# Re-staged FP4 feed-forward pipeline across all five phases of a batch, with LayerNorm statistics one batch further ahead, and a three-piece vector-side decay in the second attention

A Trainium2 kernel in raw Bass, reviewed for correctness before it was run.

## The reference

~~~python
import numpy as np
import jax
import jax.numpy as jnp
def _softmax(x, axis=-1):
    return jax.nn.softmax(x, axis=axis)
def _gelu(x):
    return jax.nn.gelu(x, approximate=True)
def _silu(x):
    return jax.nn.silu(x)
def _sigmoid(x):
    return jax.nn.sigmoid(x)
def _layernorm(x, axis=-1, eps=1e-05):
    m = jnp.mean(x, axis=axis, keepdims=True)
    v = jnp.var(x, axis=axis, keepdims=True)
    return (x - m) / jnp.sqrt(v + eps)
def _scatter_add(tgt, idx, src, axis=0):
    return tgt.at[idx].add(src)
def _segment_sum(src, seg, n):
    return jax.ops.segment_sum(src, seg, n)
kernel_name = 'mk_macaron_d2_jaxref_r8_4c7148'
def setup_inputs(seed: int=0):
    np.random.seed(seed)
    _w = jnp.asarray
    def _L0_attn_setup():
        import jax, jax.numpy as jnp
        import numpy as np
        B, L, D = (2, 256, 128)
        H, HD = (16, 64)
        LD = 32
        key = jax.random.key(seed)
        ks = jax.random.split(key, 6)
        s = lambda fan_in: 1.0 / np.sqrt(fan_in)
        x_bld = jax.random.normal(ks[0], (B, L, D), dtype=jnp.float32)
        Wq = jax.random.normal(ks[1], (D, H, HD), dtype=jnp.float32) * s(D)
        Wkv_down = jax.random.normal(ks[2], (D, LD), dtype=jnp.float32) * s(D)
        Wk_up = jax.random.normal(ks[3], (LD, H, HD), dtype=jnp.float32) * s(LD)
        Wv_up = jax.random.normal(ks[4], (LD, H, HD), dtype=jnp.float32) * s(LD)
        Wout = jax.random.normal(ks[5], (H, HD, D), dtype=jnp.float32) * s(H * HD)
        return {'x_bld': x_bld, 'Wq': Wq, 'Wkv_down': Wkv_down, 'Wk_up': Wk_up, 'Wv_up': Wv_up, 'Wout': Wout}
    _L0_attn_in = _L0_attn_setup()
    def _L0_ffn_setup():
        import jax, jax.numpy as jnp
        import numpy as np
        HIDDEN = 128
        INTER = 512
        key = jax.random.key(seed)
        k1, k2, k3, k4, k5 = jax.random.split(key, 5)
        hidden_states = jax.random.normal(k1, (4, 256, HIDDEN), dtype=jnp.float32)
        W1 = jax.random.normal(k2, (HIDDEN, INTER), dtype=jnp.float32) * (1.0 / np.sqrt(HIDDEN))
        b1 = jax.random.normal(k3, (INTER,), dtype=jnp.float32) * 0.02
        W2 = jax.random.normal(k4, (INTER, HIDDEN), dtype=jnp.float32) * (1.0 / np.sqrt(INTER))
        b2 = jax.random.normal(k5, (HIDDEN,), dtype=jnp.float32) * 0.02
        return {'hidden_states': hidden_states, 'W1': W1, 'b1': b1, 'W2': W2, 'b2': b2}
    _L0_ffn_in = _L0_ffn_setup()
    def _L1_attn_setup():
        import jax, jax.numpy as jnp
        import numpy as np
        import math
        N_HEAD = 16
        HEAD_QKV = 128
        WM_DECAY_LENGTH = 256
        WM_DECAY_RATE = 1.0
        WM_ECHOIC = 16
        def decay_weight_matrix(n):
            dl = WM_DECAY_LENGTH - WM_ECHOIC + 1
            nums = jnp.linspace(0.0, 1.0, dl)
            decay_values = 1.0 - jnp.power(nums, 1.0 / (np.e * WM_DECAY_RATE))
            decay_values = jnp.concatenate([jnp.ones(WM_ECHOIC - 1), decay_values])
            decay_values = decay_values[:n]
            idx = jnp.arange(n)[:, None] - jnp.arange(n)[None, :]
            mat = decay_values[jnp.clip(idx, 0, n - 1)]
            return jnp.tril(mat).astype(jnp.float32)
        key = jax.random.key(seed)
        k1, k2, k3 = jax.random.split(key, 3)
        B, T, C = (2, 256, 128)
        x = jax.random.normal(k1, (B, T, C), dtype=jnp.float32)
        W_attn = jax.random.normal(k2, (C, 3 * HEAD_QKV), dtype=jnp.float32) * (1.0 / math.sqrt(C))
        W_proj = jax.random.normal(k3, (HEAD_QKV, C), dtype=jnp.float32) * (1.0 / math.sqrt(HEAD_QKV))
        return {'x': x, 'W_attn': W_attn, 'W_proj': W_proj}
    _L1_attn_in = _L1_attn_setup()
    def _L1_ffn_setup():
        import jax, jax.numpy as jnp
        import numpy as np
        BLOCK = 16
        _GRID = jnp.array([0.0, 0.5, 1.0, 1.5, 2.0, 3.0, 4.0, 6.0], dtype=jnp.float32)
        _MID = jnp.array([0.25, 0.75, 1.25, 1.75, 2.5, 3.5, 5.0], dtype=jnp.float32)
        def fp4_quant_dequant(x):
            shape = x.shape
            xb = x.reshape(shape[:-1] + (shape[-1] // BLOCK, BLOCK))
            scale = jnp.max(jnp.abs(xb), axis=-1, keepdims=True) / 6.0
            scale = jnp.maximum(scale, jnp.float32(1e-12))
            xn = xb / scale
            idx = jnp.searchsorted(_MID, jnp.abs(xn))
            q = _GRID[idx] * jnp.sign(xn) * scale
            return q.reshape(shape)
        def fp4_linear(x, w):
            xq = fp4_quant_dequant(x)
            wq = fp4_quant_dequant(w)
            return jnp.einsum('bsk,nk->bsn', xq, wq)
        key = jax.random.key(seed)
        k1, k2, k3, k4 = jax.random.split(key, 4)
        H, I = (128, 352)
        x = jax.random.normal(k1, (4, 512, H), dtype=jnp.float32)
        w_gate = jax.random.normal(k2, (I, H), dtype=jnp.float32) * 0.02
        w_up = jax.random.normal(k3, (I, H), dtype=jnp.float32) * 0.02
        w_down = jax.random.normal(k4, (H, I), dtype=jnp.float32) * 0.02
        return {'x': x, 'w_gate': w_gate, 'w_up': w_up, 'w_down': w_down}
    _L1_ffn_in = _L1_ffn_setup()
    _d = {'L0_attn_x_bld': _L0_attn_in['x_bld'], 'L0_attn_Wq': _L0_attn_in['Wq'], 'L0_attn_Wkv_down': _L0_attn_in['Wkv_down'], 'L0_attn_Wk_up': _L0_attn_in['Wk_up'], 'L0_attn_Wv_up': _L0_attn_in['Wv_up'], 'L0_attn_Wout': _L0_attn_in['Wout'], 'L0_ffn_W1': _L0_ffn_in['W1'], 'L0_ffn_b1': _L0_ffn_in['b1'], 'L0_ffn_W2': _L0_ffn_in['W2'], 'L0_ffn_b2': _L0_ffn_in['b2'], 'L1_attn_W_attn': _L1_attn_in['W_attn'], 'L1_attn_W_proj': _L1_attn_in['W_proj'], 'L1_ffn_w_gate': _L1_ffn_in['w_gate'], 'L1_ffn_w_up': _L1_ffn_in['w_up'], 'L1_ffn_w_down': _L1_ffn_in['w_down']}
    _x0 = _d['L0_attn_x_bld']
    _d['L0_attn_x_bld'] = jax.random.normal(jax.random.fold_in(jax.random.key(seed), 1), (8, 512, 128), dtype=_x0.dtype)
    del _x0
    return _d
def reference(L0_attn_x_bld, L0_attn_Wq, L0_attn_Wkv_down, L0_attn_Wk_up, L0_attn_Wv_up, L0_attn_Wout, L0_ffn_W1, L0_ffn_b1, L0_ffn_W2, L0_ffn_b2, L1_attn_W_attn, L1_attn_W_proj, L1_ffn_w_gate, L1_ffn_w_up, L1_ffn_w_down):
    def _L0_attn_ref(x_bld, Wq, Wkv_down, Wk_up, Wv_up, Wout):
        import jax, jax.numpy as jnp
        import numpy as np
        B, L, D = (2, 256, 128)
        H, HD = (16, 64)
        LD = 32
        q_blhd = jnp.einsum('bld,dhk->blhk', x_bld, Wq)
        latent_bll = jnp.einsum('bld,dc->blc', x_bld, Wkv_down)
        k_blhd = jnp.einsum('blc,chk->blhk', latent_bll, Wk_up)
        v_blhd = jnp.einsum('blc,chk->blhk', latent_bll, Wv_up)
        attn = jnp.einsum('bqhd,bkhd->bhqk', q_blhd, k_blhd) / jnp.sqrt(jnp.asarray(HD, dtype=x_bld.dtype))
        l = x_bld.shape[1]
        mask = (jnp.arange(l)[None, :] <= jnp.arange(l)[:, None])[None, None]
        neg_inf = jnp.finfo(attn.dtype).min
        attn = jax.nn.softmax(jnp.where(mask, attn, neg_inf), axis=-1)
        y_blhd = jnp.einsum('bhqk,bkhd->bqhd', attn, v_blhd)
        return jnp.einsum('bqhd,hdo->bqo', y_blhd, Wout)
    def _L0_ffn_ref(hidden_states, W1, b1, W2, b2):
        import jax, jax.numpy as jnp
        import numpy as np
        HIDDEN = 128
        INTER = 512
        h = jax.nn.relu(jnp.einsum('bsh,hi->bsi', hidden_states, W1) + b1)
        return jnp.einsum('bsi,ih->bsh', h, W2) + b2
    def _L1_attn_ref(x, W_attn, W_proj):
        import jax, jax.numpy as jnp
        import numpy as np
        import math
        N_HEAD = 16
        HEAD_QKV = 128
        WM_DECAY_LENGTH = 256
        WM_DECAY_RATE = 1.0
        WM_ECHOIC = 16
        def decay_weight_matrix(n):
            dl = WM_DECAY_LENGTH - WM_ECHOIC + 1
            nums = jnp.linspace(0.0, 1.0, dl)
            decay_values = 1.0 - jnp.power(nums, 1.0 / (np.e * WM_DECAY_RATE))
            decay_values = jnp.concatenate([jnp.ones(WM_ECHOIC - 1), decay_values])
            decay_values = decay_values[:n]
            idx = jnp.arange(n)[:, None] - jnp.arange(n)[None, :]
            mat = decay_values[jnp.clip(idx, 0, n - 1)]
            return jnp.tril(mat).astype(jnp.float32)
        B, T, C = x.shape
        hd = HEAD_QKV // N_HEAD
        qkv = x @ W_attn
        q, k, v = jnp.split(qkv, 3, axis=-1)
        q = q.reshape(B, T, N_HEAD, hd).transpose(0, 2, 1, 3)
        k = k.reshape(B, T, N_HEAD, hd).transpose(0, 2, 1, 3)
        v = v.reshape(B, T, N_HEAD, hd).transpose(0, 2, 1, 3)
        att = jnp.einsum('bhqd,bhkd->bhqk', q, k) * (1.0 / math.sqrt(hd))
        causal = jnp.tril(jnp.ones((T, T), dtype=bool))
        att = jnp.where(causal, att, -jnp.inf)
        att = jax.nn.softmax(att, axis=-1)
        att = att * decay_weight_matrix(T)
        y = jnp.einsum('bhqk,bhkd->bhqd', att, v)
        y = y.transpose(0, 2, 1, 3).reshape(B, T, HEAD_QKV)
        return y @ W_proj
    def _L1_ffn_ref(x, w_gate, w_up, w_down):
        import jax, jax.numpy as jnp
        import numpy as np
        BLOCK = 16
        _GRID = jnp.array([0.0, 0.5, 1.0, 1.5, 2.0, 3.0, 4.0, 6.0], dtype=jnp.float32)
        _MID = jnp.array([0.25, 0.75, 1.25, 1.75, 2.5, 3.5, 5.0], dtype=jnp.float32)
        def fp4_quant_dequant(x):
            shape = x.shape
            xb = x.reshape(shape[:-1] + (shape[-1] // BLOCK, BLOCK))
            scale = jnp.max(jnp.abs(xb), axis=-1, keepdims=True) / 6.0
            scale = jnp.maximum(scale, jnp.float32(1e-12))
            xn = xb / scale
            idx = jnp.searchsorted(_MID, jnp.abs(xn))
            q = _GRID[idx] * jnp.sign(xn) * scale
            return q.reshape(shape)
        def fp4_linear(x, w):
            xq = fp4_quant_dequant(x)
            wq = fp4_quant_dequant(w)
            return jnp.einsum('bsk,nk->bsn', xq, wq)
        gate = fp4_linear(x, w_gate)
        y = fp4_linear(x, w_up)
        h = jax.nn.silu(gate) * y
        return fp4_linear(h, w_down)
    x = L0_attn_x_bld
    x = x + 0.5 * _L0_ffn_ref(_layernorm(x, axis=-1), L0_ffn_W1, L0_ffn_b1, L0_ffn_W2, L0_ffn_b2)
    x = x + _L0_attn_ref(_layernorm(x, axis=-1), L0_attn_Wq, L0_attn_Wkv_down, L0_attn_Wk_up, L0_attn_Wv_up, L0_attn_Wout)
    x = x + 0.5 * _L0_ffn_ref(_layernorm(x, axis=-1), L0_ffn_W1, L0_ffn_b1, L0_ffn_W2, L0_ffn_b2)
    x = x + 0.5 * _L1_ffn_ref(_layernorm(x, axis=-1), L1_ffn_w_gate, L1_ffn_w_up, L1_ffn_w_down)
    x = x + _L1_attn_ref(_layernorm(x, axis=-1), L1_attn_W_attn, L1_attn_W_proj)
    x = x + 0.5 * _L1_ffn_ref(_layernorm(x, axis=-1), L1_ffn_w_gate, L1_ffn_w_up, L1_ffn_w_down)
    return x
_drawn_inputs = setup_inputs
def setup_inputs(seed=0):
    import zlib
    import numpy as np
    out = dict(_drawn_inputs(seed))
    spreads = {}
    factors = {'L0_ffn_b1': 4.997,
     'L0_ffn_b2': 3.195,
     'L1_ffn_w_gate': 7.394,
     'L1_ffn_w_up': 7.296,
     'L1_ffn_w_down': 7.356}
    for name, (base, spread) in spreads.items():
        noise = np.random.default_rng([zlib.crc32(name.encode()), seed]).standard_normal(out[name].shape)
        drawn = base * np.exp(spread * noise) if base else spread * noise
        out[name] = jnp.asarray(drawn.astype(out[name].dtype))
    for name, factor in factors.items():
        out[name] = (out[name] * factor).astype(out[name].dtype)
    return out
~~~

## The kernel before

This version passed the check below.

Parts that the change does not touch are left out, as marked.

~~~python
from contextlib import ExitStack
import numpy as np
import concourse.bass as bass
from concourse import mybir
F32 = mybir.dt.float32
F32R = mybir.dt.float32r
BF16 = mybir.dt.bfloat16
U32 = mybir.dt.uint32
ALU = mybir.AluOpType
ACT = mybir.ActivationFunctionType
AX = mybir.AxisListType.X
P = 128
B, L, D = 8, 512, 128
T = L // P
INTER = 512
C1 = INTER // P
H = 16
G = 4
NG = H // G
LD, HD = 32, 64
HD2 = 8
FI = 352
FT = (FI + P - 1) // P
FR = FI - (FT - 1) * P
BLK = 16
EPS = 1e-5
NEG = -1e30
ROWS = 96
UNITS = 10
PCOL = (0, 512, 1024, 896)
PW = 1280
DECAYED = ((0, 384), (512, PW))
NAT_PIECES = (((0, 3, 0),), ((0, 0, 0), (0, 2, 128)), ((1, 3, 0),), ((1, 0, 0), (1, 2, 128)),
              ((0, 1, 0), (1, 1, 256)))
MAIN_PIECES = (((0, 0, 0),), ((1, 0, 0),), ((0, 1, 0), (0, 3, 384)), ((1, 1, 0), (1, 3, 384)),
               ((0, 2, 0), (1, 2, 256)))
MAGIC = 1.5 * 2.0 ** 22
SCALE_STEPS = 12
WCOLS = 2 * FT * P + FI
class Buffers:
    pass
class Quant:
    def __init__(self, scale, inv, mg):
        self.scale, self.inv, self.mg = scale, inv, mg
class Neighbours:
    def __init__(self, prev, cur, next):
        self.prev, self.cur, self.next = prev, cur, next
class LayerSems:
    def __init__(self, sem, i):
        self.layer = i
        self.stat = sem(f"l{i}_stat")
        self.aggr = sem(f"l{i}_aggr")
        self.ve = sem(f"l{i}_ve")
        self.rstd = sem(f"l{i}_rstd")
        self.n = sem(f"l{i}_n")
        self.tr = sem(f"l{i}_tr")
        self.nT = sem(f"l{i}_nT")
        self.res = sem(f"l{i}_res")
class MlpSems(LayerSems):
    def __init__(self, sem, i):
# ... lines 61 to 65 left out
class AttentionSems(LayerSems):
    def __init__(self, sem, i):
# ... lines 68 to 93 left out
        self.v = sem(f"l{i}_v")
        self.dc = sem(f"l{i}_dc")
        self.dd = sem(f"l{i}_dd")
        self.ps = sem(f"l{i}_ps")
        self.qst = [sem(f"l{i}_qst{j}") for j in range(2)] if i == 1 else None
# ... lines 99 to 110 left out
def decay_table():
# ... lines 112 to 114 left out
    curve = np.concatenate([np.ones(echoic - 1, np.float32), curve])
    table = np.zeros((P, PW), np.float32)
    for j in range(T):
        dist = np.arange(L - P * j)[None, :] - np.arange(P)[:, None]
        table[:, PCOL[j]:PCOL[j] + L - P * j] = np.where(
            dist >= 0, curve[np.clip(dist, 0, curve.size - 1)], 0)
    return table
FIRST = Neighbours(cur=True, prev=False, next=True)
MID = Neighbours(cur=True, prev=True, next=True)
LAST = Neighbours(cur=True, prev=True, next=False)
DRAIN = Neighbours(cur=False, prev=True, next=False)
def target(kind, b, par, g, lag):
    s = g - lag
    if 0 <= s < NG:
        return (b, par, s) if kind.cur else None
    if s < 0:
        return (b - 1, 1 - par, s + NG) if kind.prev else None
    return (b + 1, 1 - par, s - NG) if kind.next else None
def for_batches(eng, body):
    body(0, 0, FIRST)
    body(1, 1, MID)
    with eng.Fori(1, B // 2 - 1) as i:
        body(i * 2, 0, MID)
        body(i * 2 + 1, 1, MID)
# ... lines 139 to 141 left out
def jobs(kind, g, u, latent):
    found = []
    if kind.next and (g, u) == (2, 0):
        found.append("turn")
    if kind.next and (g, u) == (3, 0) and latent:
        found.append("latent")
    if kind.next and (g, u) == (3, 1 if latent else UNITS - 1):
        found.append("values")
    if u == 2 and target(kind, 0, 0, g, 1):
        found.append("maxima")
    if u == (3 if g == 3 else 5) and target(kind, 0, 0, g, -2) and not latent:
        found.append("keys")
    if kind.prev and g == 3 and 4 <= u < 4 + NG:
        found.append("spread")
    if u == UNITS - 1 and target(kind, 0, 0, g, -2):
        found.append("queries")
    if kind.prev and (g, u) == (3, UNITS - 1):
        found.append("output")
    return found
def wait(eng, sem, count):
    if not (isinstance(count, int) and count <= 0):
        eng.wait_ge(sem, count)
def ln_raw(dve, k, s, b):
    if k.x_ready[s.layer] is not None:
# ... lines 166 to 169 left out
def ln_moments(dve, k, s, b):
# ... lines 171 to 176 left out
    dve.tensor_scalar(k.ve[:, :], k.mv[:, :, 1], EPS, None, ALU.add).then_inc(s.ve, 1)
def ln_stats(dve, k, s, b):
    ln_raw(dve, k, s, b)
    ln_moments(dve, k, s, b)
def ln_rstd(pool, k, s, b):
    pool.wait_ge(s.ve, b + 1)
    pool.tensor_tensor(k.rstd[:, :], k.ve[:, :], k.half_neg[:, :], ALU.pow).then_inc(s.rstd, 1)
def ln_apply(dve, k, s, b, free, tiles=range(T)):
    if tiles[0] == 0:
        dve.wait_ge(s.rstd, b + 1)
        wait(dve, free, b)
    for t in tiles:
        last = dve.tensor_scalar(k.nrm[:, t, :], k.x[:, b, t, :], k.mv[:, t, 0:1],
                                 k.rstd[:, t:t + 1], ALU.subtract, ALU.mult)
    if tiles[-1] == T - 1:
        last.then_inc(s.n, 1)
def ln_start(dve, k, s, before=None):
    ln_stats(dve, k, s, 0)
    if before is not None:
        dve.wait_ge(before.tr, B)
    ln_apply(dve, k, s, 0, s.tr)
def turn_tiles(pe, k, dst, src):
    for t in range(T):
        last = pe.transpose(dst[:, t * P:(t + 1) * P], src[:, t, :], k.ident[:, :])
    return last
def mlp_tensor(pe, k, s):
    def turn(b):
        pe.wait_ge(s.n, b + 1)
        wait(pe, s.nT, b)
        turn_tiles(pe, k, k.bank[4], k.nrm).then_inc(s.tr, 1)
    def body(b, more):
        pe.wait_ge(s.nT, b + 1)
        for c in range(C1):
            wait(pe, s.h, b * C1 + (c - 1))
            pe.matmul(k.bank[c % 2][:, :], k.w1[:, c * P:(c + 1) * P], k.nT[:, :],
                      start=True, stop=True).then_inc(s.hp, 1)
        if more:
            turn(b + 1)
        pe.wait_ge(s.h, b * C1 + C1)
        wait(pe, s.res, b)
# ... lines 217 to 220 left out
        last.then_inc(s.y, 1)
    turn(0)
    body(0, True)
    with pe.Fori(1, B - 1) as b:
        body(b, True)
    body(B - 1, False)
def mlp_scalar(act, k, s):
    def turned(b):
        act.wait_ge(s.tr, b + 1)
        act.activation(k.nT[:, :], k.bank[4][:, :], ACT.Copy).then_inc(s.nT, 1)
    def body(b, more):
        for c in range(C1):
# ... lines 233 to 238 left out
    body(0, True)
    with act.Fori(1, B - 1) as b:
        body(b, True)
    body(B - 1, False)
def mlp_vector(dve, k, s, then, aside=None, stages=0):
    def body(b, more, later):
        if more:
            ln_apply(dve, k, s, b + 1, s.tr)
        if later:
            ln_stats(dve, k, s, b + 2)
        if not more:
            then()
# ... lines 251 to 253 left out
        dve.scalar_tensor_tensor(xs, k.bank[5][:, :], 0.5, xs, ALU.mult, ALU.add).then_inc(s.res, 1)
    ln_stats(dve, k, s, 1)
    for b in range(stages):
        body(b, True, True)
        aside(b)
    with dve.Fori(stages, B - 2) as b:
        body(b, True, True)
    body(B - 2, True, False)
    body(B - 1, False, False)
def mlp_gpsimd(pool, k, s, aside=None):
    def body(b, later):
        if later:
            ln_rstd(pool, k, s, b + 2)
        pool.wait_ge(s.n, b + 1)
        pool.tensor_tensor(k.x[:, b, :, :], k.x[:, b, :, :],
                           k.b2[:, :].unsqueeze(1).to_broadcast([P, T, D]), ALU.add).then_inc(s.xb, 1)
    ln_rstd(pool, k, s, 1)
    if aside is not None:
        aside()
    body(0, True)
    with pool.Fori(1, B - 2) as b:
        body(b, True)
    body(B - 2, False)
    body(B - 1, False)
def att_tensor(pe, k, s, latent):
    pv_lag = 3 if latent else 4
# ... lines 280 to 282 left out
    def spare():
        i = turn_of[0]
        turn_of[0] = 1 - i
        for sem, count in free[i]:
            wait(pe, sem, count)
        return i, k.bank[6 + i]
    def queries(rows, g, j, c0, n):
        if latent:
            return k.stack[0:rows, G * g + j, c0:c0 + n]
        return k.qpair[0:rows, g, c0:c0 + n]
    def keys(rows, par, g, j, c0, n):
# ... lines 294 to 370 left out
    def values(b, par, g, j):
        if j == 0:
# ... lines 373 to 376 left out
            else:
                pe.wait_ge(s.v, b + 1)
                pe.wait_ge(s.dc, NG * b + (g + 1))
                pe.wait_ge(s.dd, NG * b + (g + 1))
        for h in range(G):
            if latent:
# ... lines 383 to 391 left out
    def project(b, par, g, what):
        i, out = spare()
        pe.wait_ge(s.nT, b + 1)
        if latent:
            pe.matmul(out[:, :], k.wqk[:, g, :, :].rearrange("p c j -> p (c j)"), k.nT[:, :],
                      start=True, stop=True).then_inc(s.q, 1)
            free[i] = [(s.qh, NG * b + (g + 1)), (s.ql, NG * b + (g + 1))]
        else:
            w, done, hi, lo = ((k.wq5, s.q, s.qh, s.ql) if what == "queries" else
                               (k.wk5, s.pk, s.kh, s.kl))
            pe.matmul(out[0:ROWS, :], w[:, g, :, :].rearrange("p a c -> p (a c)"), k.nT[:, :],
                      start=True, stop=True).then_inc(done, 1)
            free[i] = [(hi, NG * b + (g + 1)), (lo, NG * b + (g + 1))]
    def turn(b):
        i, out = spare()
        pe.wait_ge(s.n, b + 1)
        turn_tiles(pe, k, out, k.nrm).then_inc(s.tr, 1)
        free[i] = [(s.nT, b + 1)]
    def latent_rows(b):
        i, out = spare()
        pe.wait_ge(s.nT, b + 1)
        pe.matmul(out[0:ROWS, :], k.wkv[:, :, :].rearrange("p a c -> p (a c)"), k.nT[:, :],
                  start=True, stop=True).then_inc(s.pk, 1)
        free[i] = [(s.kh, b + 1), (s.kl, b + 1)]
    def batch_values(b):
        i, out = spare()
        pe.wait_ge(s.nT, b + 1)
        w = LD if latent else D
        for t in range(T):
            last = pe.matmul(out[:, t * w:(t + 1) * w], k.nT[:, t * P:(t + 1) * P],
                             k.wkv[:, 0, :] if latent else k.wv5[:, :], start=True, stop=True)
        last.then_inc(s.vp, 1)
# ... lines 424 to 441 left out
    def body(b, par, kind):
        if kind is FIRST:
            left = [(s.ql, 2)] if latent else [(s.ql, 2), (s.kl, 2)]
        elif isinstance(b, int) and b == 1:
            left = [(s.mr, NG - 1), (s.ql, NG + 2)] if latent else [(s.v, 2), (s.ql, NG + 2)]
        else:
# ... lines 448 to 450 left out
        for g in range(NG):
            lag = [target(kind, b, par, g, n) for n in range(5)]
            ahead = target(kind, b, par, g, -2)
            for u in range(UNITS):
# ... lines 455 to 458 left out
                for job in jobs(kind, g, u, latent):
                    if job == "turn":
                        turn(b + 1)
                    elif job == "latent":
                        latent_rows(b + 1)
# ... lines 464 to 471 left out
                    else:
                        project(*ahead, job)
                if u % 2 == 1 and u < 2 * T:
                    if lag[3] and not latent:
                        sums(*lag[3], u // 2)
                    if lag[pv_lag]:
                        values(*lag[pv_lag], u // 2)
                if latent and u == UNITS - 2 and lag[3]:
                    sums(*lag[3], 0)
                    sums(*lag[3], 1)
    turn(0)
    if latent:
        latent_rows(0)
# ... lines 485 to 489 left out
def att_scalar(act, k, s, latent):
    pv_lag = 3 if latent else 4
    turn_of = [0]
    def spare():
        i = turn_of[0]
        turn_of[0] = 1 - i
        return k.bank[6 + i]
    def maxima(b, par, g):
        bank = spare()
# ... lines 499 to 505 left out
    def exps(b, par, g, u):
        n = 4 * UNITS * b + (UNITS * g + u)
        if u == 0 and latent:
            wait(act, s.ps, 3 * NG * b + 3 * (g - 1))
        elif u == 0:
            wait(act, s.dc, NG * b + (g - 1))
            wait(act, s.dd, NG * b + (g - 1))
        act.wait_ge(s.main, n + 1)
        src = k.bank[2 + u % 2]
# ... lines 515 to 535 left out
    def turned(b):
        bank = spare()
        act.wait_ge(s.tr, b + 1)
        act.activation(k.nT[:, :], bank[:, :], ACT.Copy).then_inc(s.nT, 1)
    def latent_rows(b, par):
        bank = spare()
# ... lines 542 to 552 left out
    def body(b, par, kind):
        turn_of[0] = 0
        for g in range(NG):
            lag = [target(kind, b, par, g, n) for n in range(5)]
            ahead = target(kind, b, par, g, -2)
            for u in range(UNITS):
                if lag[2]:
                    exps(*lag[2], u)
                for job in jobs(kind, g, u, latent):
                    if job == "turn":
                        turned(b + 1)
                    elif job == "latent":
# ... lines 565 to 571 left out
                    else:
                        spare()
                if u == UNITS - 2 and lag[pv_lag]:
                    pb, pp, pg = lag[pv_lag]
                    act.wait_ge(s.pv, NG * pb + (pg + 1))
                    act.activation(k.yT[:, pp, pg, :], k.bank[4][:, :], ACT.Copy).then_inc(s.yt, 1)
            if g == 2 and kind.prev:
                act.wait_ge(s.den, NG * b if latent else b)
                wait(act, s.rd, NG * b - NG)
# ... lines 581 to 589 left out
def att_vector(dve, k, s, latent, then):
    turn_of = [0]
    def spare():
        i = turn_of[0]
        turn_of[0] = 1 - i
        return k.bank[6 + i]
    def top(b, par, g, u):
        n = 4 * UNITS * b + (UNITS * g + u)
# ... lines 598 to 650 left out
        xs = k.x[:, b, :, :].rearrange("p t d -> p (t d)")
        dve.tensor_tensor(xs, bank[:, :], xs, ALU.add).then_inc(s.res, 1)
    def body(b, par, kind):
        def follow(g, u):
            for job in jobs(kind, g, u, latent):
                if job == "latent":
                    latent_rows(b + 1, 1 - par)
                elif job == "spread":
                    normalise(b - 1, 1 - par, u - 4)
                elif job == "output":
                    residual(b - 1)
                elif job in ("queries", "keys"):
                    project(*target(kind, b, par, g, -2), job)
                else:
                    spare()
        turn_of[0] = 0
        for g in range(NG):
            if kind is DRAIN and g == 3:
                then()
            dec = None if latent else target(kind, b, par, g, 3)
            for u in range(UNITS):
                if kind.cur:
                    top(b, par, g, u)
                if u > 0:
                    follow(g, u - 1)
                if g == 3 and kind.prev and u < NG:
                    inverse(b - 1, u)
                if dec and u in (4, 7):
                    decay(dve, k, s, dec, G - 1, G, s.dd, (DECAYED[u == 7],))
                if g == 0 and kind.next and u == 3:
                    ln_raw(dve, k, s, b + 1)
                if g == 0 and kind.next and u == 6:
                    ln_moments(dve, k, s, b + 1)
                if g == 1 and kind.next and u in (3, 6):
                    ln_apply(dve, k, s, b + 1, s.tr, (0, 1) if u == 3 else (2, 3))
            if kind.cur:
                split_top(b, par, g)
            follow(g, UNITS - 1)
    spare()
    if latent:
        latent_rows(0, 0)
    spare()
    for g in (0, 1):
        for job in ("queries",) if latent else ("queries", "keys"):
            project(0, 0, g, job)
    for_batches(dve, body)
def decay(eng, k, s, at, h0, h1, done, pieces):
    b, par, g = at
    if pieces[0] == DECAYED[0]:
        eng.wait_ge(s.ex, 4 * UNITS * b + UNITS * (g + 1))
        wait(eng, s.pv, NG * b + (g - 1))
    for h in range(h0, h1):
        for c0, c1 in pieces:
            last = eng.tensor_tensor(k.pdec[:, g % 2, h, c0:c1], k.probs[:, g % 2, h, c0:c1],
                                     k.decay[:, c0:c1], ALU.mult)
    if pieces[-1] == DECAYED[-1]:
        last.then_inc(done, 1)
def att_gpsimd(pool, k, s, latent):
    def mask_keys(b, par, g):
        if isinstance(b, int) and b == 0:
            pool.wait_ge(k.hmade, 1)
        pool.wait_ge(s.kl, NG * b + (g + 1))
        wait(pool, s.main, 4 * UNITS * b - 4 * UNITS + UNITS * (g + 1))
        pool.tensor_tensor(k.gate_pool[:, g:g + 1], k.half_neg[:, 0:1], k.half_neg[:, 1:2],
                           ALU.mult)
        for j in range(G):
            last = pool.tensor_scalar(k.stack[0:ROWS, G * g + j, :],
                                      k.kst[0:ROWS, g % 2, :].bitcast(F32),
                                      k.hmask[0:ROWS, j:j + 1], 1.0, ALU.mult, ALU.mult)
        last.then_inc(s.kz, 1)
    def sum_tiles(b, par, g):
        n = 3 * NG * b + 3 * g
        p, out = k.probs[:, g % 2, :, :], k.psum[:, g % 2, :, :]
        pool.wait_ge(s.ex, 4 * UNITS * b + UNITS * (g + 1))
        wait(pool, s.den, NG * b + (g - 1))
        pool.tensor_tensor(out, p[:, :, P:L], p[:, :, PCOL[1]:PCOL[1] + 3 * P], ALU.add)\
            .then_inc(s.ps, 1)
        pool.wait_ge(s.ps, n + 1)
        pool.tensor_tensor(out[:, :, P:], out[:, :, P:], p[:, :, PCOL[2]:PCOL[2] + 2 * P], ALU.add)\
            .then_inc(s.ps, 1)
        pool.wait_ge(s.ps, n + 2)
        pool.tensor_tensor(out[:, :, 2 * P:], out[:, :, 2 * P:], p[:, :, PCOL[3]:PCOL[3] + P],
                           ALU.add).then_inc(s.ps, 1)
    def body(b, par, kind):
        for g in range(NG):
            if g == 1 and kind.next:
                ln_rstd(pool, k, s, b + 1)
            if latent:
                at = target(kind, b, par, g, 3)
                if at:
                    sum_tiles(*at)
            else:
                dec = target(kind, b, par, g, 3)
                if dec:
                    decay(pool, k, s, dec, 0, G - 1, s.dc, DECAYED)
                ahead = target(kind, b, par, g, -2)
                if ahead:
                    mask_keys(*ahead)
    if not latent:
        mask_keys(0, 0, 0)
        mask_keys(0, 0, 1)
    for_batches(pool, body)
def att_sync(sp, k, s):
    def project(b, par, g):
        c, heads = 2 * (g % 2), slice(G * g, G * g + G)
        sp.wait_ge(s.qh, NG * b + (g + 1))
        for r in (0, 64):
            sp.dma_start(k.stack[r:r + LD, heads, :].bitcast(F32), k.qpair[:, c, :].bitcast(F32))\
              .then_inc(s.qst[g % 2], 16)
        sp.wait_ge(s.ql, NG * b + (g + 1))
        sp.dma_start(k.stack[32:64, heads, :].bitcast(F32), k.qpair[:, c + 1, :].bitcast(F32))\
          .then_inc(s.qst[g % 2], 16)
    def body(b, par, kind):
        for g in range(NG):
            rows = target(kind, b, par, g, 1)
            if rows:
                rb, _, rg = rows
                sp.wait_ge(s.mr, NG * rb + (rg + 1))
                sp.dma_start(k.stack[ROWS:ROWS + 2, G * rg:G * rg + G, :].bitcast(F32),
                             k.mrow[:, rg % 2, :].bitcast(F32)).then_inc(s.mst[rg % 2], 16)
            ahead = target(kind, b, par, g, -2)
            if ahead:
                project(*ahead)
    project(0, 0, 0)
    project(0, 0, 1)
    for_batches(sp, body)
def unit_of(b, pair, more):
    return 3 * b + 1 + (0 if pair == 0 else 2 if more else 1)
def fp4_tensor(pe, k, s):
    def turn(b, unit):
        pe.wait_ge(s.pq, 3 * unit + 3)
        wait(pe, s.nT, b)
        turn_tiles(pe, k, k.bank[7], k.xq).then_inc(s.tr, 1)
    def gate_up(b, t):
        if t % 2 == 0:
            wait(pe, s.hm, 2 * b + t // 2)
        for i in range(2):
            last = pe.matmul(k.bank[2 * (t % 2) + i][:, 0:FI], k.nT[:, t * P:(t + 1) * P],
                             k.wgu[:, i, :], start=True, stop=True)
        last.then_inc(s.gu, 1)
    def down(b, pair, more, between=None):
        pe.wait_ge(s.pq, 3 * unit_of(b, pair, more) + 3)
        for t in range(2):
            for c in range(FT):
                w = P if c < FT - 1 else FR
                last = pe.transpose(k.bank[4 + t][0:w, c * P:(c + 1) * P],
                                    k.h[:, pair, t, c * P:c * P + w], k.ident[:, :])
            last.then_inc(s.ht, 1)
        if between is not None:
            between()
        for t in range(2):
            n = 2 * pair + t
            pe.wait_ge(s.hT, T * b + (n + 1))
            if n == 0:
                wait(pe, s.res, b)
            for c in range(FT):
                w = P if c < FT - 1 else FR
                last = pe.matmul(k.bank[6][:, n * P:(n + 1) * P], k.hqT[0:w, t, c, :],
                                 k.wdn[0:w, c, :], start=(c == 0), stop=(c == FT - 1))
            last.then_inc(s.dn, 1)
    def body(b, more, first=False):
        pe.wait_ge(s.nT, b + 1)
        for t in (0, 1):
            gate_up(b, t)
        if not first:
            down(b - 1, 1, True)
        for t in (2, 3):
            gate_up(b, t)
        down(b, 0, more)
        if more:
            turn(b + 1, 3 * b + 2)
    turn(0, 0)
    body(0, True, True)
    with pe.Fori(1, B - 1) as b:
        body(b, True)
    body(B - 1, False)
    down(B - 1, 1, False)
def fp4_scalar(act, k, s):
    def turned(b):
        act.wait_ge(s.tr, b + 1)
        act.activation(k.nT[:, :], k.bank[7][:, :], ACT.Copy).then_inc(s.nT, 1)
    def gate(b, t):
        act.wait_ge(s.gu, T * b + (t + 1))
        if t % 2 == 0:
            wait(act, s.hm, 2 * b + t // 2)
        act.activation(k.sg[:, t % 2, :], k.bank[2 * (t % 2)][:, 0:FI], ACT.Silu).then_inc(s.sg, 1)
    def copy_h(b, t):
        bank = k.bank[4 + t % 2]
        act.wait_ge(s.ht, T * b + (t + 1))
        wait(act, s.dn, T * b + (t - 1))
        act.activation(k.hqT[0:FR, t % 2, FT - 1, :], bank[0:FR, (FT - 1) * P:FT * P], ACT.Copy)
        act.activation(k.hqT[:, t % 2, 0:FT - 1, :].rearrange("p c t -> p (c t)"),
                       bank[:, 0:(FT - 1) * P], ACT.Copy).then_inc(s.hT, 1)
    def body(b, more, first=False):
        for t in (0, 1):
            gate(b, t)
        if not first:
            for t in (2, 3):
                copy_h(b - 1, t)
        for t in (2, 3):
            gate(b, t)
        for t in (0, 1):
            copy_h(b, t)
        if more:
            turned(b + 1)
    turned(0)
    body(0, True, True)
    with act.Fori(1, B - 1) as b:
        body(b, True)
    body(B - 1, False)
    for t in (T - 2, T - 1):
        copy_h(B - 1, t)
def fp4_vector(dve, k, s, then=None):
    def quantise(unit, src, xn, q):
        nb = src.shape[1]
        halves = tuple(enumerate((slice(0, nb // 2), slice(nb // 2, nb))))
        n = SCALE_STEPS * unit
        for h, i in halves:
            dve.tensor_reduce(q.scale[:, i], src[:, i, :], AX, ALU.max, apply_absolute_value=True)\
               .then_inc(s.dq, 1)
        for h, i in halves:
            dve.wait_ge(s.dq, n + (h + 1))
            dve.tensor_scalar(q.scale[:, i], q.scale[:, i], 1.0 / 6.0, 1e-12, ALU.mult, ALU.max)\
               .then_inc(s.dq, 1)
        for h, i in halves:
            dve.wait_ge(s.dq, n + (h + 3))
            dve.reciprocal(q.inv[:, i], q.scale[:, i]).then_inc(s.dq, 1)
        for h, i in halves:
            dve.wait_ge(s.dq, n + (h + 5))
            dve.tensor_tensor(xn[:, i, :], src[:, i, :],
                              q.inv[:, i].unsqueeze(2).to_broadcast([P, nb // 2, BLK]), ALU.mult)\
               .then_inc(s.dq, 1)
        for h, i in halves:
            dve.wait_ge(s.dq, n + (h + 7))
            dve.tensor_scalar(q.mg[:, i, :].bitcast(U32), xn[:, i, :].bitcast(U32), 0x7F800000, None,
                              ALU.bitwise_and).then_inc(s.dq, 1)
        for h, i in halves:
            dve.wait_ge(s.dq, n + (h + 9))
            dve.tensor_scalar(q.mg[:, i, :], q.mg[:, i, :], 1.0, MAGIC, ALU.max, ALU.mult)\
               .then_inc(s.dq, 1)
    def tiles(b, pair, more):
        dve.wait_ge(s.sg, T * b + 2 * (pair + 1))
        wait(dve, s.ht, T * b + 2 * (pair - 1))
        for t in range(2):
            last = dve.tensor_tensor(k.h[:, pair, t, :], k.sg[:, t, :],
                                     k.bank[2 * t + 1][:, 0:FI], ALU.mult)
        last.then_inc(s.hm, 1)
        dve.wait_ge(s.hm, 2 * b + (pair + 1))
        h = k.h[:, pair, :, :].rearrange("p t (n c) -> p (t n) c", c=BLK)
        quantise(unit_of(b, pair, more), h, h, k.hquant[pair])
    def norm(b, unit, before):
        dve.wait_ge(s.n, b + 1)
        wait(dve, s.pq, 3 * (before + 1))
        quantise(unit, k.nrm[:, :, :].rearrange("p t (n c) -> p (t n) c", c=BLK), k.xn,
                 k.xquant)
    def residual(b):
        dve.wait_ge(s.dn, T * b + T)
        xs = k.x[:, b, :, :].rearrange("p t d -> p (t d)")
        dve.scalar_tensor_tensor(xs, k.bank[6][:, :], 0.5, xs, ALU.mult, ALU.add).then_inc(s.res, 1)
    def body(b, more, first=False):
        if more:
            ln_stats(dve, k, s, b + 1)
        tiles(b, 0, more)
        if more:
            ln_apply(dve, k, s, b + 1, s.stat)
            norm(b + 1, 3 * b + 2, 0 if first else 3 * b - 1)
        if not first:
            residual(b - 1)
        tiles(b, 1, more)
    norm(0, 0, -1)
    body(0, True, True)
    with dve.Fori(1, B - 1) as b:
        body(b, True)
    body(B - 1, False)
    if then is not None:
        then()
    residual(B - 1)
def fp4_gpsimd(pool, k, s):
    def round_to_grid(unit, xn, q, out):
        n = 3 * unit
        nb = xn.shape[1]
        pool.wait_ge(s.dq, SCALE_STEPS * unit + SCALE_STEPS)
        pool.tensor_tensor(xn, xn, q.mg, ALU.add).then_inc(s.pq, 1)
        pool.wait_ge(s.pq, n + 1)
        pool.tensor_tensor(xn, xn, q.mg, ALU.subtract).then_inc(s.pq, 1)
        pool.wait_ge(s.pq, n + 2)
        pool.tensor_tensor(out, xn, q.scale.unsqueeze(2).to_broadcast([P, nb, BLK]), ALU.mult)\
            .then_inc(s.pq, 1)
    def tiles(b, pair, more):
        h = k.h[:, pair, :, :].rearrange("p t (n c) -> p (t n) c", c=BLK)
        round_to_grid(unit_of(b, pair, more), h, k.hquant[pair], h)
    def norm(b, unit):
        wait(pool, s.tr, b)
        round_to_grid(unit, k.xn, k.xquant,
                      k.xq[:, :, :].rearrange("p t (n c) -> p (t n) c", c=BLK))
    def body(b, more):
        if more:
            ln_rstd(pool, k, s, b + 1)
        tiles(b, 0, more)
        if more:
            norm(b + 1, 3 * b + 2)
        tiles(b, 1, more)
    norm(0, 0)
    body(0, True)
    with pool.Fori(1, B - 1) as b:
        body(b, True)
    body(B - 1, False)
def build(nc, a, layers=6):
    ctx = ExitStack()
    with ctx:
        k = Buffers()
        def sb(name, shape, dt=F32):
            return ctx.enter_context(nc.sbuf_tensor(name, shape, dt))
        def sem(name):
            return ctx.enter_context(nc.semaphore(name))
        k.bank = [ctx.enter_context(nc.psum_tensor(f"bank{i}", [P, 512], F32)) for i in range(8)]
        k.x = sb("x", [P, B, T, D])
        k.ident = sb("ident", [P, P])
        k.ident_b = sb("ident_b", [P, P], BF16)
        k.mask_q = sb("mask_q", [P, L], BF16)
        k.mask_k = sb("mask_k", [P, P], BF16)
        k.half_neg = sb("half_neg", [P, T])
        k.gate_dve = sb("gate_dve", [P, 1 + UNITS])
        k.gate_pool = sb("gate_pool", [P, NG])
        k.w1 = sb("w1", [P, INTER])
        k.w2 = sb("w2", [P, C1, D])
        k.b1 = sb("b1", [P, C1])
        k.b2 = sb("b2", [P, D])
        k.wkv = sb("wkv", [P, 3, LD])
        k.wqk = sb("wqk", [P, NG, LD, G])
        k.wvo = sb("wvo", [P, NG, D])
        k.dsel = sb("dsel", [P, NG, LD])
        k.bsel = sb("bsel", [P, NG, P])
        k.wq5 = sb("wq5", [P, NG, 3, 32])
# ... lines 985 to 989 left out
        k.wdn = sb("wdn", [P, FT, D])
        k.decay = sb("decay", [P, PW])
        k.stats = sb("stats", [P, T, 6])
        k.mv = sb("mv", [P, T, 2])
        k.ve = sb("ve", [P, T])
        k.rstd = sb("rstd", [P, T])
        k.nrm = sb("nrm", [P, T, D])
        k.nT = sb("nT", [P, L])
        k.stack = sb("stack", [ROWS + 2 * G, H, L], F32R)
        k.qpair = sb("qpair", [P, 4, L], F32R)
# ... lines 1000 to 1007 left out
        k.rden = sb("rden", [P, L])
        k.probs = sb("probs", [P, 2, G, PW])
        k.arena = sb("arena", [P, 2 * G * PW])
        k.pdec = k.arena[:, :].rearrange("p (a h c) -> p a h c", a=2, h=G)
        k.psum = k.arena[:, 2048:2048 + 2 * G * 3 * P].rearrange("p (a h c) -> p a h c", a=2, h=G)
        def cutter(flat):
            at = [0]
            def cut(*shape):
                n = int(np.prod(shape))
                v = flat[:, at[0]:at[0] + n]
                at[0] += n
                if len(shape) == 2:
                    return v.rearrange("p (a b) -> p a b", a=shape[0])
                if len(shape) == 3:
                    return v.rearrange("p (a b c) -> p a b c", a=shape[0], b=shape[1])
                return v
            return cut
        cut = cutter(k.arena)
        k.hT = cut(C1, L)
# ... lines 1027 to 1029 left out
        def quant_buffers(n):
            nb = n // BLK
            return Quant(scale=cut(nb), inv=cut(nb), mg=cut(n).rearrange("p (n c) -> p n c", c=BLK))
        k.hquant = [quant_buffers(2 * FI), quant_buffers(2 * FI)]
        k.xquant = quant_buffers(T * D)
# ... lines 1035 to 1048 left out
        S = [kinds[i](sem, i) for i in range(layers)]
# ... lines 1050 to 1061 left out
        def _(sp):
            def load(dst, src, done):
                sp.dma_start(dst, src).then_inc(done, 16)
            load(k.x[:, 0, :, :], x_dram[0], ld_x0)
            load(k.w1[:, :], a["L0_ffn_W1"], ld_mlp)
# ... lines 1067 to 1080 left out
            sp.wait_ge(zeroed, 1)
            gate = w4[:, 0:FT * P].rearrange("p (c n) -> p c n", c=FT)
            up = w4[:, FT * P:2 * FT * P].rearrange("p (c n) -> p c n", c=FT)
            for w, n in ((gate, "L1_ffn_w_gate"), (up, "L1_ffn_w_up")):
                load(w[:, 0:FT - 1, :], a[n][0:(FT - 1) * P, :].rearrange("(c p) n -> p c n", p=P), ld_w4)
                load(w[0:FR, FT - 1, :], a[n][(FT - 1) * P:FI, :], ld_w4)
            load(w4[:, 2 * FT * P:], a["L1_ffn_w_down"], ld_w4)
            load(wattn, a["L1_attn_W_attn"], ld_l4)
            load(k.wv5[:, :], a["L1_attn_W_attn"][:, 2 * D:], ld_l4)
            load(k.decay[:, :], a["decay"], ld_l4)
            for h in range(H):
                load(k.wp5[(h % G) * 32:(h % G) * 32 + HD2, h // G, :],
# ... lines 1093 to 1105 left out
        def _(pool):
# ... lines 1107 to 1122 left out
            def selectors():
# ... lines 1124 to 1150 left out
                pool.wait_ge(by_pool, 3)
            ln_rstd(pool, k, S[0], 0)
            mlp_gpsimd(pool, k, S[0], selectors)
            if layers > 1:
                ln_rstd(pool, k, S[1], 0)
                att_gpsimd(pool, k, S[1], True)
            if layers > 2:
                ln_rstd(pool, k, S[2], 0)
                pool.wait_ge(S[1].res, B)
                pool.memset(pat[0:2 * G, :, :], 0.0).then_inc(by_pool, 1)
                for half in range(2):
                    pool.wait_ge(by_pool, 4 + half)
                    done = by_pool if half == 0 else made
                    pool.affine_select(out=pat[0:2 * G, :, :], in_=pat[0:2 * G, :, :],
                                       compare_op=ALU.not_equal, fill=1.0, base=-G * half,
                                       pattern=[[-1, G], [0, L]], channel_multiplier=1).then_inc(done, 1)
                mlp_gpsimd(pool, k, S[2])
            if layers > 3:
                ln_rstd(pool, k, S[3], 0)
                fp4_gpsimd(pool, k, S[3])
            if layers > 4:
                ln_rstd(pool, k, S[4], 0)
                pool.wait_ge(S[3].res, B)
                pool.memset(k.pdec[:, :, :, 384:512], 0.0).then_inc(by_pool, 1)
                att_gpsimd(pool, k, S[4], False)
            if layers > 5:
                ln_rstd(pool, k, S[5], 0)
                pool.wait_ge(S[4].res, B)
                fp4_gpsimd(pool, k, S[5])
# ... lines 1180 to 1336 left out
_INS = ['L0_attn_x_bld', 'L0_attn_Wq', 'L0_attn_Wkv_down', 'L0_attn_Wk_up', 'L0_attn_Wv_up',
        'L0_attn_Wout', 'L0_ffn_W1', 'L0_ffn_b1', 'L0_ffn_W2', 'L0_ffn_b2', 'L1_attn_W_attn',
        'L1_attn_W_proj', 'L1_ffn_w_gate', 'L1_ffn_w_up', 'L1_ffn_w_down']
def kernel(**inputs):
# ... lines 1341 to 1345 left out
    for name in _INS:
        arr = _np.ascontiguousarray(inputs[name])
        arrays[f"in_{name}"] = arr
        aps[name] = nc.dram_tensor(f"in_{name}", arr.shape, F32, kind="ExternalInput").ap()
    arrays["in_decay"] = decay_table()
    aps["decay"] = nc.dram_tensor("in_decay", (P, PW), F32, kind="ExternalInput").ap()
    aps["out"] = nc.dram_tensor("out_x", (B, L, D), F32, kind="ExternalOutput").ap()
# ... lines 1353 to 1356 left out
~~~

## The change

The FP4 layers now start the next batch earlier. Its normalised activations are quantised, transposed and sent through the first two gate/up tiles before the current batch's first down projection, and LayerNorm statistics run two batches ahead. Unit numbering, semaphore thresholds and the prologue and epilogue of every engine are renumbered to match. In the decayed attention, the vector engine's share of the decay multiply is cut into three shorter pieces at units 1, 4 and 7, so that it blocks other vector work for less time.

~~~diff
--- before.py
+++ after.py
@@ -29,8 +29,9 @@
 UNITS = 10
 PCOL = (0, 512, 1024, 896)
 PW = 1280
 DECAYED = ((0, 384), (512, PW))
+PARTS = ((0, 384), (512, 896), (896, PW))
 NAT_PIECES = (((0, 3, 0),), ((0, 0, 0), (0, 2, 128)), ((1, 3, 0),), ((1, 0, 0), (1, 2, 128)),
               ((0, 1, 0), (1, 1, 256)))
 MAIN_PIECES = (((0, 0, 0),), ((1, 0, 0),), ((0, 1, 0), (0, 3, 384)), ((1, 1, 0), (1, 3, 384)),
                ((0, 2, 0), (1, 2, 256)))
@@ -674,10 +675,10 @@
                 if u > 0:
                     follow(g, u - 1)
                 if g == 3 and kind.prev and u < NG:
                     inverse(b - 1, u)
-                if dec and u in (4, 7):
-                    decay(dve, k, s, dec, G - 1, G, s.dd, (DECAYED[u == 7],))
+                if dec and u in (1, 4, 7):
+                    decay(dve, k, s, dec, G - 1, G, s.dd, (PARTS[u // 3],), PARTS)
                 if g == 0 and kind.next and u == 3:
                     ln_raw(dve, k, s, b + 1)
                 if g == 0 and kind.next and u == 6:
                     ln_moments(dve, k, s, b + 1)
@@ -693,18 +694,18 @@
     for g in (0, 1):
         for job in ("queries",) if latent else ("queries", "keys"):
             project(0, 0, g, job)
     for_batches(dve, body)
-def decay(eng, k, s, at, h0, h1, done, pieces):
+def decay(eng, k, s, at, h0, h1, done, pieces, all_pieces):
     b, par, g = at
-    if pieces[0] == DECAYED[0]:
+    if pieces[0] == all_pieces[0]:
         eng.wait_ge(s.ex, 4 * UNITS * b + UNITS * (g + 1))
         wait(eng, s.pv, NG * b + (g - 1))
     for h in range(h0, h1):
         for c0, c1 in pieces:
             last = eng.tensor_tensor(k.pdec[:, g % 2, h, c0:c1], k.probs[:, g % 2, h, c0:c1],
                                      k.decay[:, c0:c1], ALU.mult)
-    if pieces[-1] == DECAYED[-1]:
+    if pieces[-1] == all_pieces[-1]:
         last.then_inc(done, 1)
 def att_gpsimd(pool, k, s, latent):
     def mask_keys(b, par, g):
         if isinstance(b, int) and b == 0:
@@ -741,9 +742,9 @@
                     sum_tiles(*at)
             else:
                 dec = target(kind, b, par, g, 3)
                 if dec:
-                    decay(pool, k, s, dec, 0, G - 1, s.dc, DECAYED)
+                    decay(pool, k, s, dec, 0, G - 1, s.dc, DECAYED, DECAYED)
                 ahead = target(kind, b, par, g, -2)
                 if ahead:
                     mask_keys(*ahead)
     if not latent:
@@ -774,15 +775,17 @@
     project(0, 0, 0)
     project(0, 0, 1)
     for_batches(sp, body)
 def unit_of(b, pair, more):
-    return 3 * b + 1 + (0 if pair == 0 else 2 if more else 1)
+    return 3 * b + 1 + pair + (1 if more else 0)
 def fp4_tensor(pe, k, s):
     def turn(b, unit):
         pe.wait_ge(s.pq, 3 * unit + 3)
         wait(pe, s.nT, b)
         turn_tiles(pe, k, k.bank[7], k.xq).then_inc(s.tr, 1)
     def gate_up(b, t):
+        if t == 0:
+            pe.wait_ge(s.nT, b + 1)
         if t % 2 == 0:
             wait(pe, s.hm, 2 * b + t // 2)
         for i in range(2):
             last = pe.matmul(k.bank[2 * (t % 2) + i][:, 0:FI], k.nT[:, t * P:(t + 1) * P],
@@ -807,20 +810,21 @@
                 w = P if c < FT - 1 else FR
                 last = pe.matmul(k.bank[6][:, n * P:(n + 1) * P], k.hqT[0:w, t, c, :],
                                  k.wdn[0:w, c, :], start=(c == 0), stop=(c == FT - 1))
             last.then_inc(s.dn, 1)
+    def gates(b, pair):
+        for t in range(2):
+            gate_up(b, 2 * pair + t)
     def body(b, more, first=False):
-        pe.wait_ge(s.nT, b + 1)
-        for t in (0, 1):
-            gate_up(b, t)
         if not first:
             down(b - 1, 1, True)
-        for t in (2, 3):
-            gate_up(b, t)
+        gates(b, 1)
+        if more:
+            turn(b + 1, 3 * b + 1)
+            gates(b + 1, 0)
         down(b, 0, more)
-        if more:
-            turn(b + 1, 3 * b + 2)
     turn(0, 0)
+    gates(0, 0)
     body(0, True, True)
     with pe.Fori(1, B - 1) as b:
         body(b, True)
     body(B - 1, False)
@@ -840,27 +844,26 @@
         wait(act, s.dn, T * b + (t - 1))
         act.activation(k.hqT[0:FR, t % 2, FT - 1, :], bank[0:FR, (FT - 1) * P:FT * P], ACT.Copy)
         act.activation(k.hqT[:, t % 2, 0:FT - 1, :].rearrange("p c t -> p (c t)"),
                        bank[:, 0:(FT - 1) * P], ACT.Copy).then_inc(s.hT, 1)
+    def pair_of(step, b, pair):
+        for t in range(2):
+            step(b, 2 * pair + t)
     def body(b, more, first=False):
-        for t in (0, 1):
-            gate(b, t)
         if not first:
-            for t in (2, 3):
-                copy_h(b - 1, t)
-        for t in (2, 3):
-            gate(b, t)
-        for t in (0, 1):
-            copy_h(b, t)
+            pair_of(copy_h, b - 1, 1)
+        pair_of(gate, b, 1)
         if more:
             turned(b + 1)
+            pair_of(gate, b + 1, 0)
+        pair_of(copy_h, b, 0)
     turned(0)
+    pair_of(gate, 0, 0)
     body(0, True, True)
     with act.Fori(1, B - 1) as b:
         body(b, True)
     body(B - 1, False)
-    for t in (T - 2, T - 1):
-        copy_h(B - 1, t)
+    pair_of(copy_h, B - 1, 1)
 def fp4_vector(dve, k, s, then=None):
     def quantise(unit, src, xn, q):
         nb = src.shape[1]
         halves = tuple(enumerate((slice(0, nb // 2), slice(nb // 2, nb))))
@@ -906,23 +909,25 @@
     def residual(b):
         dve.wait_ge(s.dn, T * b + T)
         xs = k.x[:, b, :, :].rearrange("p t d -> p (t d)")
         dve.scalar_tensor_tensor(xs, k.bank[6][:, :], 0.5, xs, ALU.mult, ALU.add).then_inc(s.res, 1)
-    def body(b, more, first=False):
-        if more:
-            ln_stats(dve, k, s, b + 1)
-        tiles(b, 0, more)
+    def body(b, more, later, first=False):
         if more:
             ln_apply(dve, k, s, b + 1, s.stat)
-            norm(b + 1, 3 * b + 2, 0 if first else 3 * b - 1)
+            norm(b + 1, 3 * b + 1, 0 if first else 3 * b - 2)
+        if later:
+            ln_stats(dve, k, s, b + 2)
+        tiles(b, 0, more)
         if not first:
             residual(b - 1)
         tiles(b, 1, more)
     norm(0, 0, -1)
-    body(0, True, True)
-    with dve.Fori(1, B - 1) as b:
-        body(b, True)
-    body(B - 1, False)
+    ln_stats(dve, k, s, 1)
+    body(0, True, True, True)
+    with dve.Fori(1, B - 2) as b:
+        body(b, True, True)
+    body(B - 2, True, False)
+    body(B - 1, False, False)
     if then is not None:
         then()
     residual(B - 1)
 def fp4_gpsimd(pool, k, s):
@@ -942,20 +947,22 @@
     def norm(b, unit):
         wait(pool, s.tr, b)
         round_to_grid(unit, k.xn, k.xquant,
                       k.xq[:, :, :].rearrange("p t (n c) -> p (t n) c", c=BLK))
-    def body(b, more):
+    def body(b, more, later):
         if more:
-            ln_rstd(pool, k, s, b + 1)
+            norm(b + 1, 3 * b + 1)
+        if later:
+            ln_rstd(pool, k, s, b + 2)
         tiles(b, 0, more)
-        if more:
-            norm(b + 1, 3 * b + 2)
         tiles(b, 1, more)
     norm(0, 0)
-    body(0, True)
-    with pool.Fori(1, B - 1) as b:
-        body(b, True)
-    body(B - 1, False)
+    ln_rstd(pool, k, s, 1)
+    body(0, True, True)
+    with pool.Fori(1, B - 2) as b:
+        body(b, True, True)
+    body(B - 2, True, False)
+    body(B - 1, False, False)
 def build(nc, a, layers=6):
     ctx = ExitStack()
     with ctx:
         k = Buffers()
~~~

## The check

The check is the build for the chip, then a run in the instruction-level simulator with its race detector on. The run must end, and the outputs must be finite and agree with the reference within bounds. The ways it can end:

A. it passes
B. a data race: two accesses to the same memory (SBUF, PSUM or DRAM) that nothing orders, a PSUM bank conflict among them
C. a semaphore race: a wait that different increments can meet, or an increment or clear that is not ordered with a wait and can change what the wait sees
D. deadlock or hang: instructions wait on each other for ever, whether the build finds the cycle, the simulator stops, or the run times out
E. NaN or inf turns up in an output or on the way
F. wrong values: finite, but they differ from the reference by more than the check allows
G. a read of memory that was never written or still holds another tile's data, or an access out of bounds
H. the build refuses the kernel: no space, an operand or instruction that the hardware rules do not allow, or a check of the builder such as low-precision accumulation
I. the chip stops the program with an error

## The review, before the run

**Unit numbering.** DVE quantises norm 0 as unit 0. In `body(b)` the norm is `3 * b + 1`, and the tiles are 3b+2 and 3b+3 while `more` holds. Batch 6 gives 19, 20, 21. Batch 7 has no norm and gives 22, 23. Pool runs the same order, and PE uses the same numbers: `turn(b + 1, 3 * b + 1)`, `down(b - 1, 1, True)` at 3b, and last `down(B - 1, 1, False)` at 23. `dq` ends at 288 and `pq` at 72.

**xn and xquant reuse.** The previous norm's unit is 3b−2, which is what `3 * b - 2` passes, and 0 for the first trip. Pool has finished reading before DVE overwrites.

**xq, bank 7, nT.**
- Pool's `wait(pool, s.tr, b)` holds xq until the previous transposes are done.
- `turn` waits for `s.nT` before it reuses bank 7.
- ACT overwrites nT in `turned(b + 1)` after `gate(b, 3)` has waited for `gu` ≥ 4b+4. All reads of the old nT are therefore complete.
- The nT wait moved into `gate_up` at `t == 0`. Tiles 2 and 3 follow in PE order, and `turn(b+1)` comes only after them.

**Banks 0–3 and sg.** `gate_up(b+1, 0)` waits for `hm` ≥ 2b+2. That increment follows DVE's reads of banks 1 and 3, and DVE had waited on `sg`, so ACT's reads of banks 0 and 2 are also over. The Trainium skill's PSUM page makes any cross-engine overlap in one bank and quadrant an error; none is left here.

**Banks 4–6, hqT, h.**
- Each `down` waits for both `hT` counts before the next `down` transposes into banks 4 and 5.
- Bank 6 is guarded by `res` ≥ b.
- `copy_h` waits for `dn` ≥ 4b+t−1.
- `h` and `hquant` are held by `ht` ≥ 4b+2(pair−1).

**LayerNorm two ahead.** This is the order `mlp_vector` already uses.
- `ln_apply(b+1)` waits for `rstd`, so `ve` is free. `norm` waits for `s.n`, so `mv` is free.
- Only then does `ln_stats(b+2)` run, and Pool's new `rstd` waits for its `ve`.
- The free condition `s.stat` is trivially met. That is acceptable because only DVE reads `nrm` here, and the `dq` waits retire those reads. These waits also order the reads after writes inside `quantise`, where the Trainium skill's VectorE page warns that the pipeline drain does not protect a same-engine read after write.

**Deadlock.** This deserves the least trust, because PE now needs batch b+1's tiles before `down(b, 0)`. For b=1:
- PE `gates(2,0)` needs `hm` ≥ 4, which comes from DVE `tiles(1,1)`.
- `tiles(1,1)` needs `residual(0)` with `dn` ≥ 4, `ht` ≥ 4 and `sg` ≥ 8.
- The first two come from `down(0,1)`, which opens PE `body(1)`. Its `hT` comes from `copy_h(0,2..3)`, which opens ACT `body(1)`.
- The third comes from `gates(1,1)`, which needs `hm` ≥ 3 from `tiles(1,0)`. That needs `sg` ≥ 6 and `ht` ≥ 2, both from PE `body(0)`.
- `down(1,0)` needs `res` ≥ 1, already past.
- ACT runs `gate(2,0)` before `copy_h(1,0)`, matching PE's order.

No cycle appears. Batch 7 only drops the look-ahead steps. The Fori ranges give 1..6 on PE and ACT, and 1..5 plus explicit bodies 6 and 7 on DVE and Pool.

**Decay.** `PARTS[u // 3]` gives 0, 1, 2 for u = 1, 4, 7. The pieces cover 0–384 and 512–1280, as before. The waits sit on the first piece, and the single `dd` increment on the last. Waiting at u=1 needs the previous slot's last exps and the values of group g−2. Both were issued in slots that do not need later DVE work; Pool already makes the same wait at the start of its slot. Pool passes `DECAYED` twice, which keeps its behaviour. Columns 384–512 still come from the memset.

**Layer boundaries and numerics.** The first touches of the arena and banks in layers 3 and 5 keep their order. `ln_stats(1)` only touches non-arena buffers. The arithmetic is unchanged. The bodies of `ln_raw` and `ln_moments` are partly hidden, but `mlp_vector` calls them in the same pattern.

Chances: A 86%, B 4%, C 1%, D 5%, E 0.5%, F 2%, G 0.5%, H 0.5%, I 0.5%.

Forecast: A

## The result

The version passed the check.

## Which parts matter

Each of these was run through the same check:

- the change without its part at lines 785 to 823 (from `if t % 2 == 0:`) of the kernel before: deadlocked ("DeadlockException: Deadlock detected! / simulate(): machine quiescent with 30 timeline(s) still parked — deadlock: /   core 0 I-11963: parked on DeviceAcquire { device: Engine { engine: PE, component: WAIT_STAGE }, role: OTHER, parts: DeviceParts { mask: 65535, mode: 0 } }")

## Why

**Transposes, copies and the order of PE and ACT.** The run with a part left out bears on this place. Lines 785 to 823 hold all of PE's re-staging in `fp4_tensor`. Without them PE keeps the old body, while ACT, DVE, Pool and `unit_of` are new.

By count, the first FP4 layer then stops in batch 0:
- PE runs `turn(0, 0)`, the four gate tiles, then `down(0, 0)`, and only after that `turn(1, 2)`.
- ACT runs `turned(0)`, all four gates, then `turned(1)`, and only later `copy_h(0, 0)`.
- Inside `down(0, 0)`, PE waits with `pe.wait_ge(s.hT, T * b + (n + 1))` for `hT` ≥ 1. That comes from `copy_h(0, 0)`, which stands after `turned(1)` on ACT.
- ACT sits in `turned(1)`, waiting for `tr` ≥ 2. That comes from `turn(1, 2)`, which stands after `down(0, 0)` on PE.

The tool text shows one of 30 parked timelines, an instruction parked on acquiring PE's `WAIT_STAGE`. It names no semaphore, so the pair is read from the code. In the full change both engines put turn and the first two gates of batch b+1 before batch b's first down or copy, and the cycle is gone.

**The early gates.** `gates(b + 1, 0)` needs `hm` ≥ 2b+2, from DVE's `tiles(b, 1)`. Before it DVE needs `dn` ≥ 4b for `residual(b - 1)`, `ht` ≥ 4b, and `sg` ≥ 4b+4. The first two come from `down(b - 1, 1)`, which stands before `gates(b, 1)`; the third comes from `gates(b, 1)` by way of ACT. Nothing here waits for `down(b, 0)`.

**nT.** PE now goes straight from `turn(b + 1, ...)` to gates that read nT. The line `pe.wait_ge(s.nT, b + 1)` under `if t == 0:` holds them until ACT's copy is complete. The `hm` wait would not, since it concerns banks 0–3 and `sg`. Without the line, PE could read nT while ACT writes it (not run alone; the left-out run puts the old wait back at the head of PE's `body`).

**Unit numbers.** DVE and Pool both run norm, tiles 0, tiles 1, with units 3b+1, 3b+2, 3b+3. `3 * b + 1 + pair + (1 if more else 0)` agrees, and gives 22 and 23 for batch 7. Keeping the old `unit_of` would give tiles 0 the norm's number, 3b+1. Its `dq` and `pq` waits would then pass on the norm's increments, before the tile's data exist (not run).

Some slips would only cost time. `turn(b + 1, 3 * b + 2)` in the new PE body asks for more `pq` than needed, and the tile that provides it does not depend on that turn (not run).

**LayerNorm two ahead.** `norm(b + 1, ...)` waits for `s.n` before `ln_stats(b + 2)` rewrites `mv`, and `ln_apply` has waited for `rstd`, so Pool is done with `ve`.

**Decay.** `PARTS` covers 0–384 and 512–1280. The waits stand on the first piece and the one `dd` increment on the last. The exps and values awaited at u=1 belong to the previous slot, by the lags of 2 and 4 against the decay's 3.

The evidence does not settle which lines of the left-out part matter singly. No run isolates the decay split or the DVE and Pool renumbering. For those only the pass of the whole is shown, and some of the lines they rest on are left out.

## On a chip

The ScalarE pages say activations come from table fits with a finite error, and the FP4 rounding that follows `ACT.Silu` is a step function, so a value near a midpoint may land on another grid point on a chip; how the simulator computes Silu is not shown. The PSUM page makes overlap in one bank and quadrant a hardware error; the waits read here exclude it inside the FP4 layers, but the handovers between layers are partly left out and no chip run is shown.

## The review in hindsight

The forecast of A was right. The step that decided it was the deadlock trace, with real counts for b=1 (`hm` ≥ 4, `dn` ≥ 4, `ht` ≥ 4, `sg` ≥ 8, `res` ≥ 1), followed by the comparison "ACT runs `gate(2,0)` before `copy_h(1,0)`, matching PE's order". The run with the PE part left out deadlocked. By reading, PE and ACT there disagree on whether batch b+1's turn comes before batch b's first down and copy, so the order of these two engines was the place to look.

The trace has a gap. It follows `gates(2,0)` through `hm` but not through the transpose: `turn` to `s.tr` to `turned` to `s.nT`. That is the link which, by reading, breaks in the left-out run. The missing step is short. `turn(2, 4)` needs `pq` ≥ 15, from Pool's norm of batch 2, which depends on DVE's norm at the head of body 1 and on `tr` ≥ 2 from the turn before. It also waits for `nT` ≥ 2, which `gates(1, 0)` has already awaited, and ACT reaches `turned(2)` straight after `gate(1, 3)`. The review's remarks on bank 7 and xq cover the safety of those buffers, not their progress.

## What to carry to other kernels

When a software pipeline across engines is re-staged, write each engine's order for one batch side by side and check every pair of handshakes: if one engine waits for A before giving B and its partner waits for B before giving A, the kernel hangs, even if every single wait has the right count. The run with only PE left in the old order deadlocked, by reading for this reason. Trace the first batch as well as a steady one, and follow every semaphore that the moved work needs, including those of the transposes and copies that feed it.
